# A change to a kernel

A Trainium2 kernel in raw Bass. Each change is traced through the code before it is run; then its result is given, and at the end why.

## The inputs

From the reference program:

~~~python
kernel_name = 'mk_prb_d1_jaxref_r4_63e233'
~~~

The reference program's inputs, by name, type and shape:

~~~text
L0_attn_hidden_states: float32 [8, 1024, 256]
L0_attn_Wq: float32 [256, 256]
L0_attn_Wk: float32 [256, 256]
L0_attn_Wv: float32 [256, 256]
L0_attn_Wo: float32 [256, 256]
L0_ffn_wqkv: float32 [2, 256, 1536]
L0_ffn_q_scale: float32 [2, 64]
L0_ffn_k_scale: float32 [2, 64]
L0_ffn_wo: float32 [2, 512, 256]
L0_ffn_ln_g: float32 [2, 256]
L0_ffn_ln_b: float32 [2, 256]
L0_ffn_w1: float32 [2, 256, 1364]
L0_ffn_b1: float32 [2, 1364]
L0_ffn_w2: float32 [2, 682, 256]
L0_ffn_b2: float32 [2, 256]
~~~

## The kernel

This version passes the check below. Parts that the changes do not touch are left out, as marked.

~~~python
from contextlib import ExitStack
import numpy as np
import concourse.bass as bass
from concourse import mybir
F32 = mybir.dt.float32
BF16 = mybir.dt.bfloat16
ALU = mybir.AluOpType
ACT = mybir.ActivationFunctionType
AX = mybir.AxisListType.X
P = 128
DIM = 256
KC = DIM // P
TILES = 8
SEQ = P * TILES
TH, TD = 16, 16
GROUPS, GH = 4, 4
VP = 32
VALUES = (slice(0, TD), slice(TD, VP))
# ... lines 19 to 24 stand in the diff
HID = 682
FB = 6
FLAST = HID - (FB - 1) * P
GATE_ROW = 64
HALF = P // 2
BAND = P + HALF
FULL = (FB - 1) * P
ENDS = GATE_ROW + FLAST
# ... lines 33 to 41 stand in the diff
            return ctx.enter_context(nc.sbuf_tensor(name, shape, dt))
        def sem(name):
            return ctx.enter_context(nc.semaphore("t_" + name))
        ps = ctx.enter_context(nc.psum_tensor("t_ps", [P, 8, 512], F32))
        RING = 3
        wqk_s = sb("wqk_s", [P, KC, 512])
        wv_s = sb("wv_s", [P, KC, TH * TD])
        wo_s = sb("two_s", [P, GROUPS // 2, DIM])
        causal_s = sb("causal_s", [P, 2 * P])
        earlier_s = sb("earlier_s", [TILES, TILES])
        eps_s = sb("eps_s", [P, 2])
# ... lines 53 to 58 stand in the diff
        xsum = sb("xsum", [P, KC, TILES])
        st = sb("t_st", [P, TILES, 6])
        mv = sb("t_mv", [P, TILES, 2])
# ... lines 62 to 68 stand in the diff
        weights = sb("weights", [P, RING * GH, 512])
        bsum = sb("bsum", [TILES, TH, VP])
        before = sb("before", [P, GROUPS, TILES])
        yT = sb("yT", [P, GROUPS, SEQ])
        den = sb("den", [P, SEQ])
        den_flat = sb("den_flat", [P, GH * SEQ // P])
# ... lines 75 to 80 stand in the diff
        var_ready = sem("var_ready")
        rstd_ready = sem("rstd_ready")
        xn_ready = sem("xn_ready")
# ... lines 84 to 89 left out
        high = sem("high")
        rest_ready = sem("rest_ready")
        mid = sem("mid")
# ... lines 93 to 98 stand in the diff
        before_ps = sem("before_ps")
        before_ready = sem("before_ready")
        score_ps = sem("score_ps")
        squared = sem("squared")
        diag = sem("diag")
        pv_done = sem("pv_done")
# ... lines 105 to 108 left out
        spread = sem("spread")
        y_group = sem("y_group")
        y_pair = sem("y_pair")
        den_ready = sem("den_ready")
        rden_ready = sem("rden_ready")
        y_tile = sem("y_tile")
        y_ready = sem("y_ready")
# ... lines 116 to 128 stand in the diff
            return 2 + 2 * (n % RING)
        def block_bank(m):
            return (4, 5, 2, 3)[m % 4]
        def by_parity(heads, odd):
            return heads.rearrange("p (a o h) d -> p a o h d", o=2, h=GH)[:, :, odd]
# ... lines 134 to 137 left out
        def _(sp):
            def load(b):
                sp.dma_start(xs[:, :, :], x[b].rearrange("(t p) d -> p t d", p=P)).then_inc(x_in, 16)
            def invert(b, g):
                i, row = b * (GROUPS - 1) + g, ONE[g % 2]
                sp.wait_ge(yT_ready, 2 * (b * GROUPS + g) + 2)
                sp.dma_start(den_flat[:, :], yT[row:P:VP, g, :]).then_inc(den_in, 16)
                sp.wait_ge(den_inverse, i + 1)
                if g >= 1:
                    sp.wait_ge(y_group, i)
                sp.dma_start(den[row:P:VP, :], den_flat[:, :]).then_inc(den_out, 16)
            def store_xn(b):
                sp.wait_ge(xn_ready, b * TILES + TILES)
                sp.dma_start(xn_d[b].rearrange("(t p) d -> p t d", p=P), xn[:, :, :]).then_inc(stored, 16)
            def store_xnT(b):
                sp.wait_ge(xnT_ready, b * TILES + TILES)
                sp.dma_start(xnT_d[b].rearrange("c p t -> p c t"), xnT[:, :, :]).then_inc(xnT_stored, 16)
            def store_attn(b):
                sp.wait_ge(ao_ready, b * TILES + TILES)
                sp.dma_start(attn_d[b].rearrange("(t p) d -> p t d", p=P), ao[:, :, :]).then_inc(stored if b + 1 < B else last_stored, 16)
            def store_parts(b, m):
                a, row, col = block_rows(m)
                if b >= 1 and m in (0, BLOCKS // 2):
                    for i in range(2):
                        sp.wait_ge(qkT_in[i], 16 * 2 * SLOTS * (2 * b))
                sp.wait_ge(low, b * BLOCKS + m + 1)
                sp.dma_start(parts_d[a, :, row:row + P, col:col + 512].rearrange("s r n -> r s n"), parts[:, m % PARTS, :, :])\
# ... lines 165 to 171 stand in the diff
                        sp.dma_start(qkT[g % 2][i * TD:(i + 1) * TD, a, :, :],
                                     parts_d[a, part, g * GH * TD:(g + 1) * GH * TD, :].rearrange("(h d) n -> d h n", d=TD))\
                            .then_inc(qkT_in[g % 2], 16)
            def heads(b):
                if b == 0:
                    sp.wait_ge(ones_set, 6 + 2 * TH)
# ... lines 178 to 190 left out
            for b in range(B):
# ... lines 192 to 202 left out
                if b < len(later):
                    sp.dma_start(*later[b]).then_inc(later_in, 16)
            sp.wait_ge(stored, 16 * (2 * B - 1))
            sp.wait_ge(xnT_stored, 16 * B)
        @block.gpsimd
        def _(pool):
# ... lines 209 to 214 stand in the diff
            pool.wait_ge(ones_set, 5)
            for h in range(TH):
                one = ONE[h // GH % 2]
                g.memset(vals[:, :, h, one:one + 1], 1.0).then_inc(ones_set, 1)
                g.memset(bsum[:, h, one:one + 1], float(P)).then_inc(ones_set, 1)
            g.memset(xnT[:, :, 0:1], 0.0).then_inc(ones_set, 1)
            def root(b):
                pool.wait_ge(var_ready, b + 1)
                g.tensor_tensor(rstd[:, :], ve[:, :], mhalf[:, :], ALU.pow).then_inc(rstd_ready, 1)
            def split(b):
# ... lines 225 to 243 stand in the diff
        def _(dve):
            v = nc.vector
# ... lines 246 to 256 left out
            def layer_norm(b, t):
# ... lines 258 to 261 left out
                v.tensor_scalar(xn[:, t, :], xs[:, t, :], mv[:, t, 0:1], rstd[:, t:t + 1],
                                ALU.subtract, ALU.mult).then_inc(xn_ready, 1)
            def invert_den(b, g):
                dve.wait_ge(den_in, 16 * (b * (GROUPS - 1) + g + 1))
                v.reciprocal(den_flat[:, :], den_flat[:, :]).then_inc(den_inverse, 1)
            def spread_den(b, g):
                dve.wait_ge(den_out, 16 * (b * (GROUPS - 1) + g + 1))
                v.stream_shuffle(den[:, :], den[:, :], [ONE[g % 2]] * 32).then_inc(spread, 1)
                dve.wait_ge(spread, 2 * (b * (GROUPS - 1) + g) + 1)
                v.tensor_scalar_mul(den[:, :], den[:, :], keep_s[:, g % 2:g % 2 + 1]).then_inc(spread, 1)
            def normalise(b, t):
                g, cols = GROUPS - 1, slice(t * P, (t + 1) * P)
                i, odd = b * TILES + t, g % 2
                if t == 0:
                    dve.wait_ge(yT_ready, 2 * (b * GROUPS + GROUPS))
                    dve.wait_ge(y_group, b * (GROUPS - 1) + g)
                else:
                    dve.wait_ge(y_tile, i)
                v.stream_shuffle(den[:, cols], yT[:, g, cols], [ONE[odd]] * 32).then_inc(den_ready, 1)
                dve.wait_ge(den_ready, i + 1)
                v.reciprocal(den[:, cols], den[:, cols]).then_inc(rden_ready, 1)
                dve.wait_ge(rden_ready, i + 1)
                v.scalar_tensor_tensor(yT[:, g, cols], yT[:, g, cols], keep_s[:, odd:odd + 1], den[:, cols], ALU.mult, ALU.mult)\
                    .then_inc(y_tile, 1)
                dve.wait_ge(y_tile, i + 1)
                v.tensor_tensor(yT[:, g, cols], yT[:, g - 1, cols], yT[:, g, cols], ALU.add).then_inc(y_ready, 1)
            def subtract_high(b, m):
                dve.wait_ge(high, b * BLOCKS + m + 1)
                if b >= 1 or m >= 2:
                    dve.wait_ge(low, b * BLOCKS + m - 1)
                v.tensor_tensor(rest[:, m % 2, :], ps[:, block_bank(m), :], parts[:, m % PARTS, 0, :], ALU.subtract).then_inc(rest_ready, 1)
            def project(b, last=None):
# ... lines 294 to 299 left out
                v.reduce_sum(xsum[:, :, :], xnT[:, :, 1:].rearrange("p c (t n) -> p c t n", n=P), AX).then_inc(xsum_ready, 1)
                if last is not None:
                    normalise(last, 3)
                for m in range(BLOCKS // 2, BLOCKS):
                    if last is not None:
                        normalise(last, m)
                    subtract_high(b, m)
            def attention(b, following):
                def add_before(g, half):
# ... lines 309 to 326 stand in the diff
                        add_before(g - 1, 1)
# ... lines 328 to 334 stand in the diff
                                tile_stats(following, t)
                        if g == 1:
                            variances(following)
                        if g % 2 and b >= len(later):
                            scale_tables((b - len(later)) * 2 + g // 2)
# ... lines 340 to 356 stand in the diff
                    dve.wait_ge(later_in, 16 * len(later))
                for t in range(2 * quarter, 2 * quarter + 2):
                    for l in range(LAYERS):
                        v.tensor_tensor(rot[:, t, l].rearrange("p a b d -> p (a b d)"), rot[:, t, l].rearrange("p a b d -> p (a b d)"),
                                        qks_s[:, l].rearrange("p a b d -> p (a b d)"), ALU.mult)
# ... lines 362 to 368 left out
            for b in range(B - 1):
                attention(b, b + 1)
                project(b + 1, b)
            attention(B - 1, None)
            for t in range(TILES):
                normalise(B - 1, t)
        @block.scalar
# ... lines 376 to 381 stand in the diff
                    act.wait_ge(xnT_stored, 16 * b)
                act.wait_ge(xnT_ps, b * TILES + t + 1)
                a.activation(xnT[:, :, 1 + t * P:1 + (t + 1) * P], ps[:, 2 + t % 2, 0:KC * P].rearrange("p (c n) -> p c n", c=KC),
                             ACT.Copy).then_inc(xnT_ready, 1)
            def copy_v(b, t):
                act.wait_ge(v_ps, b * TILES + t + 1)
                for odd in range(2):
# ... lines 389 to 394 stand in the diff
                elif t == 0:
                    act.wait_ge(stored, 16 * (2 * b + 2))
                act.wait_ge(ao_ps, b * TILES + t + 1)
# ... lines 398 to 403 stand in the diff
                    act.wait_ge(parts_out[0], 16 * (BLOCKS // 2) * (b + 1))
                act.wait_ge(qk_ps, b * BLOCKS + m + 1)
                a.activation(parts[:, m % PARTS, 0, :], ps[:, block_bank(m), :], ACT.Copy).then_inc(high, 1)
            def copy_mid(b, m):
                act.wait_ge(rest_ready, b * BLOCKS + m + 1)
                a.activation(parts[:, m % PARTS, 1, :], rest[:, m % 2, :], ACT.Copy).then_inc(mid, 1)
# ... lines 410 to 415 left out
            def copy_before(b):
                if b >= 1:
                    act.wait_ge(yT_ready, 2 * b * GROUPS)
# ... lines 419 to 424 left out
            def project(b, last=None):
# ... lines 426 to 446 left out
                copy_mid(b, BLOCKS - 1)
                if last is not None:
# ... lines 449 to 463 stand in the diff
                project(b + 1, b)
            attention(B - 1)
            for t in range(TILES):
                copy_out(B - 1, t)
        @block.tensor
        def _(pe):
            mm, tr = nc.tensor.matmul, nc.tensor.transpose
            pe.wait_ge(const_in, CONST_IN)
            def x_T(b, t):
# ... lines 473 to 475 left out
                for c in range(KC):
                    last = tr(ps[:, 2 + t % 2, c * P:(c + 1) * P], xn[:, t, c * P:(c + 1) * P], id_s[:, :])
                last.then_inc(xnT_ps, 1)
            def values(b, t):
                pe.wait_ge(xnT_ready, b * TILES + t + 1)
                if t >= 2:
# ... lines 482 to 487 stand in the diff
                f = a * TH * TD + row
                pe.wait_ge(xnT_ready, b * TILES + TILES)
                if m >= 4:
                    pe.wait_ge(rest_ready, b * BLOCKS + m - 3)
                for c in range(KC):
                    last = mm(ps[:, block_bank(m), :], wqk_s[:, c, f:f + P], xnT[:, c, 1 + col:1 + col + 512], start=(c == 0), stop=(c == KC - 1))
                last.then_inc(qk_ps, 1)
            def out_project(b, t):
                if t == 0:
                    pe.wait_ge(y_pair, b + 1)
# ... lines 498 to 515 left out
            def project(b, last_b=None):
# ... lines 517 to 530 left out
                    if last_b is not None:
                        out_project(last_b, m - 4)
                if last_b is not None:
# ... lines 534 to 585 stand in the diff
                project(b + 1, b)
# ... lines 587 to 597 stand in the diff
    with ExitStack() as ctx:
        def sb(name, shape, dt=F32):
            return ctx.enter_context(nc.sbuf_tensor(name, shape, dt))
        def sem(name):
            return ctx.enter_context(nc.semaphore("f_" + name))
# ... lines 603 to 606 left out
        ps = ctx.enter_context(nc.psum_tensor("f_ps", [P, 8, 512], F32))
# ... lines 608 to 694 left out
        score_ps = sem("score_ps")
# ... lines 696 to 724 left out
        MIDDLE, OWN, OLDEST, NEWEST = range(4)
        ROUNDS = PAIRS * TILES
        SLOTS = 4 * ROUNDS
# ... lines 728 to 760 left out
        def _(sp):
# ... lines 762 to 770 left out
            def load_residual(s, it):
                if s == 1 and it == ROUNDS - TILES:
                    sp.wait_ge(last_stored, 16)
# ... lines 774 to 780 left out
            def keep_k(step):
                n, s, l, it = step
                sp.wait_ge(score_ps, 4 * n + 4)
# ... lines 784 to 831 left out
            sp.dma_start(wo_s[:, :, :, :], wo).then_inc(wo_in, 16)
# ... lines 833 to 905 left out
        def _(dve):
# ... lines 907 to 914 left out
            def squares(step, a, sq_ready, normed, summed, done):
# ... lines 916 to 951 left out
            def normalise(step, q):
                n, s, l, it = step
                four = slice(4 * q, 4 * q + 4)
                dve.wait_ge(exped, 4 * n + 2 * q + 2)
                v.reciprocal(rsum[:, four], psum[:, four]).then_inc(rsum_ready, 1)
                dve.wait_ge(rsum_ready, 2 * n + q + 1)
                for h in range(4 * q, 4 * q + 4):
                    last = v.tensor_scalar_mul(chances(h), chances(h), rsum[:, h:h + 1])
                    if h % 2:
                        last.then_inc(prob, 1)
# ... lines 962 to 1048 left out
        def _(act):
# ... lines 1050 to 1082 left out
            def copy_qT(step):
                n, s, l, it = step
                act.wait_ge(qT_ps, n + 1)
                a.activation(qT[:, :, :], ps[:, QT, :].rearrange("p (c n) -> p c n", n=P), ACT.Copy).then_inc(qT_ready, 1)
# ... lines 1087 to 1093 left out
            def copy_pT(step):
                n, s, l, it = step
                for i in range(3):
                    act.wait_ge(pT_ps, 3 * n + i + 1)
                    a.activation(pT[:, 4 * i:4 * i + 4, :].rearrange("p a n -> p (a n)"), ps[:, i, :], ACT.Copy).then_inc(pT_ready, 1)
            def copy_oT(step):
                n, s, l, it = step
                act.wait_ge(oT_ps, n + 1)
                a.activation(oT[:, :, :].rearrange("p (z y) n -> p y z n", y=2),
                             ps[:, OT:OT + 2, 0:2 * P].rearrange("p y (z n) -> p y z n", n=P), ACT.Copy).then_inc(oT_ready, 1)
            def gelus(step):
# ... lines 1105 to 1107 left out
                for j in range(FB):
                    if j % 2 == 0:
                        act.wait_ge(up_ps, 3 * n + j // 2 + 1)
                    if j < FB - 1:
                        last = a.activation(act_u[:, j, :], ps[:, UP[j // 2], (j % 2) * 256 + P:(j % 2) * 256 + 2 * P], ACT.Gelu,
                                            bias=b1_s[:, l, 1, j:j + 1])
                    else:
                        last = a.activation(act_u[0:FLAST, j, :], ps[GATE_ROW:GATE_ROW + FLAST, UP[j // 2], 256:256 + P], ACT.Gelu,
                                            bias=b1_s[GATE_ROW:GATE_ROW + FLAST, l, 1, j:j + 1])
# ... lines 1117 to 1146 left out
        def _(pe):
            mm, tr = nc.tensor.matmul, nc.tensor.transpose
            def x_T(step):
# ... lines 1150 to 1154 left out
                tr(ps[:, XT, P:2 * P], xmid[s][:, it % 2, 0:P], id_s[:, :]).then_inc(xT_ps, 1)
# ... lines 1156 to 1173 left out
            def scores(step, att, ffn, p):
                n, s, l, it = step
                if p == 0 and n == 0:
                    pe.wait_ge(zeroed, ZEROED)
                if p == 0:
                    pe.wait_ge(kT_ready, n + 1)
                    pe.wait_ge(qT_ready, n + 1)
                if p == 0 and not att and some(n):
                    pe.wait_ge(pT_ready, 3 * n)
                if p == 2 and ffn:
                    pe.wait_ge(x2_ready, ffn[0] + 1)
                for k in range(2):
                    middle, corner = k * 256 + k * HALF, k * 256 + (1 - k) * P
                    for q in (p, p + 1):
                        h = PAIRS_OF_HEADS[q][k]
                        r = slice(h % 2 * HD, h % 2 * HD + HD)
                        for half in range(2):
                            rows = slice(half * HALF, half * HALF + HALF)
                            mm(ps[rows, SCORES[q], middle:middle + P], qT[r, h // 2, rows], kT[s][l][r, h // 2, HALF:HALF + P],
                               start=True, stop=True)
                    for q in (p, p + 1):
                        h = PAIRS_OF_HEADS[q][k]
                        r = slice(h % 2 * HD, h % 2 * HD + HD)
                        for half in range(2):
                            rows = slice(half * HALF, half * HALF + HALF)
                            last = mm(ps[rows, SCORES[q], corner:corner + HALF], qT[r, h // 2, rows],
                                      kT[s][l][r, h // 2, half * BAND:half * BAND + HALF], start=True, stop=True)
                        if k == 1:
                            last.then_inc(score_ps, 1)
# ... lines 1203 to 1214 left out
            def attend(step):
                n, s, l, it = step
                pe.wait_ge(v_ready, n + 1)
                pe.wait_ge(v_placed[s][l], 32 * it + 32)
                def place_of(h):
                    return slice(h % 2 * HD, h % 2 * HD + HD), OT + h // 2 % 2, h // 4 * P
                for h in range(HEADS):
                    if h in (0, 2):
                        pe.wait_ge(pT_ready, 3 * n + h // 2 + 1)
                    part, bank, c = place_of(h)
                    mm(ps[part, bank, c:c + P], vw[s][l][:, MIDDLE, h * HD:(h + 1) * HD], pT[:, h, :], start=(h < 4), stop=False,
                       skip_group_check=True)
                pe.wait_ge(pT_ready, 3 * n + 3)
                for four in range(2):
                    for half in range(2):
                        for k in range(4):
                            h = 4 * four + (0, 2, 1, 3)[k]
                            part, bank, c = place_of(h)
                            r = slice(h // 2 % 2 * HALF, h // 2 % 2 * HALF + HALF)
                            vals = OLDEST if half == 0 else NEWEST if h // 2 % 2 == 0 else OWN
                            last = mm(ps[part, bank, c + half * HALF:c + half * HALF + HALF], vw[s][l][r, vals, h * HD:(h + 1) * HD],
                                      pT[r, HEADS + 2 * four + h % 2, half * HALF:half * HALF + HALF], start=False, stop=(half == 1),
                                      skip_group_check=True)
                last.then_inc(oT_ps, 1)
# ... lines 1239 to 1313 left out
def transformer_constants():
    half = np.arange(0, HD, 2, dtype=np.float32)
# ... lines 1316 to 1333 left out
def program(nc, B, d, xn_d, attn_d, parts_d, xnT_d, out):
    with ExitStack() as ctx:
        wqkv_s = ctx.enter_context(nc.sbuf_tensor("wqkv_s", [P, LAYERS, KC, 3 * INNER], F32))
        id_s = ctx.enter_context(nc.sbuf_tensor("id_s", [P, P], F32))
        ao = ctx.enter_context(nc.sbuf_tensor("ao", [P, TILES, DIM], F32))
        rot = ctx.enter_context(nc.sbuf_tensor("rot", [P, TILES, LAYERS, 2, 2, HD], F32))
        qks_s = ctx.enter_context(nc.sbuf_tensor("qks_s", [P, LAYERS, 2, 2, HD], F32))
        masks_s = ctx.enter_context(nc.sbuf_tensor("masks_s", [P, 2, 2 * P + 1], F32))
        last_stored = ctx.enter_context(nc.semaphore("last_stored"))
# ... lines 1343 to 1349 stand in the diff
    return w.reshape(-1, P, w.shape[-1]).transpose(1, 0, 2)
def kernel(**inputs):
    import concourse.bacc as _bacc
    from concourse.bass_utils import run_bass_kernel_spmd as _run
    a = {k: np.asarray(v) for k, v in inputs.items()}
    x = a["L0_attn_hidden_states"]
    B = x.shape[0]
# ... lines 1357 to 1372 left out
    arrays = {
# ... lines 1374 to 1380 left out
        "b1": b1.reshape(LAYERS, 2, FB, P).transpose(3, 0, 1, 2),
        "w2": w2.reshape(LAYERS, FB, P, DIM).transpose(2, 0, 1, 3),
        "ln": ln.reshape(LAYERS, 2, KC, P).transpose(3, 0, 1, 2),
        "scales": scales,
        "ident": np.eye(P, dtype=np.float32),
# ... lines 1386 to 1391 stand in the diff
    nc = _bacc.Bacc("TRN2", target_bir_lowering=False, num_devices=1)
    d = {k[:-5]: nc.dram_tensor(k, v.shape, mybir.dt.from_np(v.dtype), kind="ExternalInput").ap() for k, v in arrays.items()}
    out = nc.dram_tensor("out_dram", x.shape, F32, kind="ExternalOutput").ap()
    xn_d = nc.dram_tensor("xn_dram", x.shape, F32).ap()
    attn_d = nc.dram_tensor("attn_dram", x.shape, F32).ap()
    parts_d = nc.dram_tensor("parts_dram", (2, 3, TH * TD, SEQ), BF16).ap()
    xnT_d = nc.dram_tensor("xnT_dram", (B, KC, P, 1 + SEQ), F32).ap()
    program(nc, B, d, xn_d, attn_d, parts_d, xnT_d, out)
    return _run(nc, [arrays], core_ids=[0]).results[0]["out_dram"]
~~~

## The check

Each version is built for the chip and then run in the instruction-level simulator with its race detector on. The run must end, and the outputs must be finite and agree with the reference within bounds. A version can fail by a data race, a semaphore race, a deadlock, NaN or inf, wrong values, a read of memory that it has not written, or a refusal by the build. The simulator fills memory that was never written with NaN and refuses most reads of bytes that still belong to an earlier tile. The race detector takes semaphore waits and drains, with what follows from them, as order. Queue order serves between TensorE's matmuls and transposes, except in the row-tile case below; on another engine it does not order a compute instruction's write after an earlier compute instruction's read, whatever the distance. It also counts as data races, when nothing orders them, two engines on one PSUM bank and 32-partition quadrant, reads included; two matmuls from different row tiles of one tiling mode into one bank and quadrant; and two Pool instructions in which different Q7 cores both read or both write the same 16 partitions, the cores being counted from each operand's start partition. A wait on an engine's compute instruction covers its earlier compute instructions. Most reads of SBUF or PSUM bytes last written under another tensor's name are refused, padding included.

## Change 1, to the kernel above

~~~diff
--- before.py
+++ after.py
@@ -19,6 +19,10 @@
 ONE = (TD, 0)
 SLOTS = 6
 SW = SLOTS * TD
+PAST = TILES // 2
+FORMS = P + VP
+PAIRS_IJ = [(i, j) for i in range(TD) for j in range(i + 1, TD)]
+ROW_PAIRS, ROW_SQUARES, ROW_LINEAR, ROW_ONE = 0, len(PAIRS_IJ), len(PAIRS_IJ) + TD, len(PAIRS_IJ) + 2 * TD
 TEPS = 32 * 1e-12
 LAYERS, HEADS, HD = 2, 8, 64
 INNER = HEADS * HD
@@ -33,9 +37,8 @@
 UPW = 2 * FULL + ENDS
 LN_EPS = 1e-5
 Q_SLOTS, K_SLOTS = (0, 0, 0, 1, 1, 2), (0, 1, 2, 0, 1, 0)
-STEPS = [[(0, 0, 0)], [(0, 1, 0)], [(1, 0, P), (3, 0, 0)], [(1, 1, 0)], [(2, 0, 2 * P), (6, 1, 0)], [(2, 1, 0)], [(3, 1, 0)], [(4, 1, 0)],
-         [(5, 1, P), (7, 1, 0)]]
-def taylor_block(nc, B, x, wqk, wv, wo, ident, causal, earlier, eps_rows, keep_rows, later, xn_d, attn_d, parts_d, xnT_d,
+STEPS = [[(0, 0, 0)], [(4, 1, 0)], [(1, 0, P), (3, 0, 0)], [(2, 0, 2 * P), (6, 1, 0)], [(5, 1, P), (7, 1, 0)]]
+def taylor_block(nc, B, x, wqk, wv, wo, ident, causal, earlier, eps_rows, keep_rows, forms, own_head, later, xn_d, attn_d, parts_d, xnT_d,
                  id_s, ao, rot, qks_s, last_stored):
     with ExitStack() as ctx:
         def sb(name, shape, dt=F32):
@@ -53,6 +56,11 @@
         keep_s = sb("keep_s", [P, 2])
         four_s = sb("four_s", [P, 1])
         mhalf = sb("mhalf", [P, TILES])
+        forms_s = sb("forms_s", [SW, FORMS], BF16)
+        own_s = sb("own_s", [P, P + 1])
+        zero_s = sb("zero_s", [P, 1])
+        krows = sb("krows", [P, GROUPS, PAST, GH, TD])
+        ksum = sb("ksum", [P, PAST * GH])
         xs = sb("xs", [P, TILES, DIM])
         xn = sb("xn", [P, TILES, DIM])
         xnT = sb("xnT", [P, KC, 1 + SEQ])
@@ -62,7 +70,15 @@
         ve = sb("t_ve", [P, TILES])
         rstd = sb("t_rstd", [P, TILES])
         PARTS = 6
-        parts = sb("parts", [P, PARTS, 3, 512], BF16)
+        shared = sb("shared", [P, PARTS, 3, 256])
+        parts = shared[:, :, :, :].bitcast(BF16)
+        space = shared[:, 2:6].rearrange("p a s n -> p (a s n)")
+        psi = space[:, 0:PAST * GH * FORMS].rearrange("p (th f) -> p th f", f=FORMS)
+        rest_w = space[:, PAST * GH * FORMS:PAST * GH * FORMS + 512]
+        small = shared[:, 0].rearrange("p s n -> p (s n)")
+        state_T = small[:, 0:FORMS]
+        state_main = small[:, FORMS:FORMS + P]
+        state_rest = small[:, FORMS + P:FORMS + 2 * P]
         rest = sb("rest", [P, 2, 512])
         vals = sb("vals", [P, TILES, TH, VP])
         qkT = [sb(f"qkT{i}", [SW, 2, GH, SEQ], BF16) for i in range(2)]
@@ -75,6 +91,7 @@
         const_in = sem("const_in")
         later_in = sem("later_in")
         ones_set = sem("ones_set")
+        forms_set = sem("forms_set")
         x_in = sem("x_in")
         stored = sem("stored")
         stats = sem("stats")
@@ -93,6 +110,14 @@
         low = sem("low")
         parts_out = [sem(f"parts_out{i}") for i in range(2)]
         qkT_in = [sem(f"qkT_in{i}") for i in range(2)]
+        krows_ready = sem("krows_ready")
+        pairs_ready = sem("pairs_ready")
+        ksum_ready = sem("ksum_ready")
+        psi_rest = sem("psi_rest")
+        state_ps = sem("state_ps")
+        state_kept = sem("state_kept")
+        turned_ps = sem("turned_ps")
+        state_ready = sem("state_ready")
         xsum_ready = sem("xsum_ready")
         bsum_ps = sem("bsum_ps")
         bsum_ready = sem("bsum_ready")
@@ -116,13 +141,21 @@
         ao_ps = sem("ao_ps")
         ao_ready = sem("ao_ready")
         consts = [(wqk_s[:, :, :], wqk), (wv_s[:, :, :], wv), (wo_s[:, :, :], wo), (id_s[:, :], ident),
-                  (causal_s[:, :], causal), (earlier_s[:, :], earlier), (eps_s[:, :], eps_rows), (keep_s[:, :], keep_rows)]
+                  (causal_s[:, :], causal), (earlier_s[:, :], earlier), (eps_s[:, :], eps_rows), (keep_s[:, :], keep_rows),
+                  (rest[0:SW, 0, 0:FORMS], forms), (own_s[:, :], own_head)]
         CONST_IN = 16 * len(consts)
         NS = len(STEPS)
+        AS = NS + 1
         BLOCKS = 8
-        DIAGONALS = {0: [(0, P)], 2: [(0, 2 * P)], 4: [(0, P), (2 * P, P)], 7: [(0, P)], 8: [(0, 2 * P)]}
-        DIAG_STEPS = list(DIAGONALS)
-        LAST_STEP = [max(i for i, step in enumerate(STEPS) if any(h == half for j, h, o in step)) for half in range(2)]
+        UNITS = [(kind, i, pair) for kind, i, pair in
+                 [("near", i, pair) for i in range(NS) for pair in range(2)] + [("state", NS, 0)] +
+                 [("past", NS, pair) for pair in range(2)] + [("rest", NS, 0)]]
+        NU = len(UNITS)
+        SQUARES = NU - 1
+        def squares_to(n):
+            return n // NU * SQUARES + sum(kind != "state" for kind, i, pair in UNITS[:n % NU])
+        DIAGONALS = {0: [(0, P)], 1: [(0, P)], 2: [(0, 2 * P)], 3: [(0, P), (2 * P, P)], 4: [(0, 2 * P)]}
+        LAST_STEP = [3, AS - 1]
         def first_column(j, half):
             return max(0, P * j - 512 * half)
         def unit_bank(n):
@@ -165,7 +198,7 @@
                     .then_inc(parts_out[m // (BLOCKS // 2)], 16)
             def load_heads(b, g):
                 if g >= 2 or b >= 1:
-                    sp.wait_ge(score_ps, (b * GROUPS + g - 1) * 2 * NS)
+                    sp.wait_ge(score_ps, (b * GROUPS + g - 1) * SQUARES)
                 sp.wait_ge(parts_out[g // 2], 16 * (BLOCKS // 2) * (b + 1))
                 for a, slots in enumerate((Q_SLOTS, K_SLOTS)):
                     for i, part in enumerate(slots):
@@ -209,6 +242,7 @@
             g = nc.gpsimd
             g.memset(mhalf[:, :], -0.5).then_inc(ones_set, 1)
             g.memset(four_s[:, :], 4.0).then_inc(ones_set, 1)
+            g.memset(zero_s[:, :], 0.0)
             g.memset(vals[:, :, :, :], 0.0).then_inc(ones_set, 1)
             g.memset(den[:, :], 1.0).then_inc(ones_set, 1)
             g.memset(bsum[:, :, :], 0.0).then_inc(ones_set, 1)
@@ -225,19 +259,41 @@
                 for m in range(BLOCKS):
                     pool.wait_ge(mid, b * BLOCKS + m + 1)
                     g.tensor_tensor(parts[:, m % PARTS, 2, :], rest[:, m % 2, :], parts[:, m % PARTS, 1, :], ALU.subtract).then_inc(low, 1)
-            def normalise(b):
-                for n in range(GROUPS - 1):
-                    pool.wait_ge(spread, 2 * (b * (GROUPS - 1) + n) + 2)
-                    g.tensor_tensor(yT[:, n, :], yT[:, n, :], den[:, :], ALU.mult).then_inc(y_group, 1)
-                    if n == 1:
-                        pool.wait_ge(y_group, b * (GROUPS - 1) + 2)
-                        g.tensor_tensor(yT[:, 1, :], yT[:, 0, :], yT[:, 1, :], ALU.add).then_inc(y_pair, 1)
-                    if n == 0 and b + 1 < B:
-                        root(b + 1)
+            def normalise(b, n):
+                pool.wait_ge(spread, 2 * (b * (GROUPS - 1) + n) + 2)
+                g.tensor_tensor(yT[:, n, :], yT[:, n, :], den[:, :], ALU.mult).then_inc(y_group, 1)
+                if n == 1:
+                    pool.wait_ge(y_group, b * (GROUPS - 1) + 2)
+                    g.tensor_tensor(yT[:, 1, :], yT[:, 0, :], yT[:, 1, :], ALU.add).then_inc(y_pair, 1)
+            def pairs(b, group):
+                if group == 0:
+                    pool.wait_ge(krows_ready, PAST * (b + 1))
+                    for half in parts_out:
+                        pool.wait_ge(half, 16 * (BLOCKS // 2) * (b + 1))
+                if b or group:
+                    pool.wait_ge(state_ps, b * GROUPS + group)
+                k = krows[:, group].rearrange("p t h d -> p (t h) d")
+                o = ROW_PAIRS
+                for i in range(TD - 1):
+                    width = TD - 1 - i
+                    last = g.tensor_tensor(psi[:, :, o:o + width], k[:, :, i:i + 1].to_broadcast([P, PAST * GH, width]),
+                                           k[:, :, i + 1:TD], ALU.mult)
+                    o += width
+                last.then_inc(pairs_ready, 1)
+            def attention(b):
+                pairs(b, 0)
+                pairs(b, 1)
+                if b + 1 < B:
+                    root(b + 1)
+                pairs(b, 2)
+                normalise(b, 0)
+                pairs(b, 3)
+                normalise(b, 1)
+                normalise(b, 2)
             root(0)
             split(0)
             for b in range(B):
-                normalise(b)
+                attention(b)
                 if b + 1 < B:
                     split(b + 1)
         @block.vector
@@ -309,18 +365,50 @@
                     tiles = slice(half * TILES // 2, (half + 1) * TILES // 2)
                     if g == 0 and half == 0:
                         dve.wait_ge(before_ready, b + 1)
-                    dve.wait_ge(pv_done, (b * GROUPS + g) * NS + LAST_STEP[half] + 1)
+                    dve.wait_ge(pv_done, (b * GROUPS + g) * AS + LAST_STEP[half] + 1)
                     v.tensor_tensor(yT[:, g, half * 512:(half + 1) * 512].rearrange("p (t n) -> p t n", n=P),
                                     ps[:, half, :].rearrange("p (t n) -> p t n", n=P),
                                     before[:, g, tiles].unsqueeze(2).to_broadcast([P, TILES // 2, P]), ALU.add).then_inc(yT_ready, 1)
                 def mask_diagonals(g, i):
-                    w = GH * (i % RING)
-                    dve.wait_ge(squared, ((b * GROUPS + g) * NS + i) * 2 + 2)
+                    w = GH * ((g * AS + i) % RING)
+                    dve.wait_ge(squared, (b * GROUPS + g) * SQUARES + 2 * i + 2)
                     for o, width in DIAGONALS[i]:
                         a = weights[:, w:w + GH, o:o + width]
                         last = v.scalar_tensor_tensor(a, a, 16.0, causal_s[:, 0:width].unsqueeze(1).to_broadcast([P, GH, width]),
                                                       ALU.add, ALU.mult)
                     last.then_inc(diag, 1)
+                def keep_state(g):
+                    group = b * GROUPS + g
+                    dve.wait_ge(state_ps, group + 1)
+                    v.tensor_copy(state_T, ps[:, unit_bank(g * NU + 2 * NS), 0:FORMS]).then_inc(state_kept, 1)
+                def turn_state(g):
+                    group, bank = b * GROUPS + g, unit_bank(g * NU + 2 * NS) + 1
+                    dve.wait_ge(turned_ps, group + 1)
+                    if group:
+                        dve.wait_ge(pv_done, group * AS)
+                    v.tensor_copy(state_main, ps[:, bank, 0:P])
+                    v.tensor_tensor(state_rest, ps[:, bank, P:2 * P], own_s[:, 0:P], ALU.mult).then_inc(state_ready, 1)
+                def other_rows(g):
+                    group = b * GROUPS + g
+                    if g == 0:
+                        dve.wait_ge(krows_ready, PAST * (b + 1))
+                        for half in parts_out:
+                            dve.wait_ge(half, 16 * (BLOCKS // 2) * (b + 1))
+                    if group:
+                        dve.wait_ge(state_ps, group)
+                    k = krows[:, g].rearrange("p t h d -> p (t h) d")
+                    squares = psi[:, :, ROW_SQUARES:ROW_SQUARES + TD]
+                    v.tensor_copy(psi[:, :, ROW_LINEAR:ROW_LINEAR + TD], k)
+                    v.reduce_sum(ksum[:, :], k, AX).then_inc(ksum_ready, 1)
+                    dve.wait_ge(ksum_ready, 4 * group + 1)
+                    v.tensor_scalar_add(ksum[:, :], ksum[:, :], 1.0).then_inc(ksum_ready, 1)
+                    dve.wait_ge(ksum_ready, 4 * group + 2)
+                    v.scalar_tensor_tensor(squares, k, 2.0, ksum[:, :].unsqueeze(2).to_broadcast([P, PAST * GH, TD]), ALU.mult, ALU.subtract)\
+                        .then_inc(ksum_ready, 1)
+                    v.tensor_scalar(psi[:, :, ROW_ONE:FORMS], ksum[:, :].unsqueeze(2).to_broadcast([P, PAST * GH, FORMS - ROW_ONE]),
+                                    -1.0 / (FORMS - ROW_ONE), 3.0 / (FORMS - ROW_ONE), ALU.mult, ALU.add).then_inc(ksum_ready, 1)
+                    dve.wait_ge(ksum_ready, 4 * group + 4)
+                    v.tensor_tensor(squares, squares, k, ALU.mult).then_inc(psi_rest, 1)
                 for g in range(GROUPS):
                     mask_diagonals(g, 0)
                     if g >= 1:
@@ -328,7 +416,9 @@
                     if following is not None and g == 0:
                         for t in range(4):
                             tile_stats(following, t)
-                    mask_diagonals(g, 2)
+                    mask_diagonals(g, 1)
+                    if g == 0:
+                        other_rows(0)
                     if following is not None:
                         if g == 0:
                             for t in range(4, TILES):
@@ -340,17 +430,21 @@
                         if g >= 2:
                             for t in range(2):
                                 layer_norm(following, (g - 2) * TILES // 2 + t)
-                    mask_diagonals(g, 4)
+                    mask_diagonals(g, 2)
                     if g >= 1:
                         invert_den(b, g - 1)
                     if following is not None and g >= 2:
                         for t in range(2, 4):
                             layer_norm(following, (g - 2) * TILES // 2 + t)
+                    mask_diagonals(g, 3)
+                    mask_diagonals(g, 4)
                     add_before(g, 0)
-                    mask_diagonals(g, 7)
-                    mask_diagonals(g, 8)
+                    keep_state(g)
                     if g >= 1:
                         spread_den(b, g - 1)
+                    turn_state(g)
+                    if g + 1 < GROUPS:
+                        other_rows(g + 1)
                 add_before(GROUPS - 1, 1)
             def scale_tables(quarter):
                 if quarter == 0:
@@ -376,6 +470,8 @@
         def _(act):
             a = nc.scalar
             act.wait_ge(const_in, CONST_IN)
+            a.activation(forms_s[:, :], rest[0:SW, 0, 0:FORMS], ACT.Copy).then_inc(forms_set, 1)
+            act.wait_ge(forms_set, 1)
             act.wait_ge(ones_set, 5 + 2 * TH)
             def copy_xT(b, t):
                 if t == 0 and b >= 1:
@@ -389,6 +485,9 @@
                     last = a.activation(by_parity(vals[:, t], odd)[:, :, :, VALUES[odd]],
                                         by_parity(ps[:, 6 + t % 2, 0:TH * TD].rearrange("p (h d) -> p h d", h=TH), odd), ACT.Copy)
                 last.then_inc(v_ready, 1)
+                if t < PAST:
+                    a.activation(krows[:, :, t, :, :], ps[:, 6 + t % 2, TH * TD:2 * TH * TD].rearrange("p (g h d) -> p g h d", h=GH, d=TD),
+                                 ACT.Copy).then_inc(krows_ready, 1)
             def copy_out(b, t):
                 if t == 0 and b == B - 1:
                     act.wait_ge(stored, 16 * (2 * b + 1))
@@ -398,6 +497,7 @@
                 a.activation(ao[:, t, :], ps[:, t % 2, 0:DIM], ACT.Copy).then_inc(ao_ready, 1)
             def copy_high(b, m):
                 if m == 0 and b >= 1:
+                    act.wait_ge(pv_done, b * GROUPS * AS)
                     for half in parts_out:
                         act.wait_ge(half, 16 * (BLOCKS // 2) * b)
                 if m == PARTS:
@@ -449,15 +549,25 @@
                     for t in range(3, TILES):
                         copy_out(last, t)
             def attention(b):
-                for s in range(GROUPS * NS):
-                    i = b * GROUPS * NS + s
-                    for pair in range(2):
-                        n = 2 * i + pair
-                        act.wait_ge(score_ps, n + 1)
-                        if i >= RING:
-                            act.wait_ge(pv_done, i - RING + 1)
-                        w, bank = GH * (s % RING) + 2 * pair, unit_bank(n)
-                        a.activation(weights[:, w:w + 2, :], ps[:, bank:bank + 2, :], ACT.Square, bias=four_s[:, :]).then_inc(squared, 1)
+                first = b * GROUPS * AS
+                for n in range(GROUPS * NU):
+                    kind, i, pair = UNITS[n % NU]
+                    s, bank = n // NU * AS + i, unit_bank(n)
+                    if kind == "state":
+                        continue
+                    act.wait_ge(score_ps, b * GROUPS * SQUARES + squares_to(n) + 1)
+                    if kind == "rest":
+                        if n // NU == 0:
+                            act.wait_ge(parts_out[1], 16 * (BLOCKS // 2) * (b + 1))
+                        if first + s >= AS:
+                            act.wait_ge(pv_done, first + s - AS + 1)
+                        a.activation(rest_w, ps[:, bank, :], ACT.Square, bias=own_s[:, P:P + 1]).then_inc(squared, 1)
+                    else:
+                        if pair == 0 and first + s >= RING:
+                            act.wait_ge(pv_done, first + s - RING + 1)
+                        w = GH * (s % RING) + 2 * pair
+                        a.activation(weights[:, w:w + 2, :], ps[:, bank:bank + 2, :], ACT.Square,
+                                     bias=four_s[:, :] if kind == "near" else zero_s[:, :]).then_inc(squared, 1)
             project(0)
             for b in range(B - 1):
                 attention(b)
@@ -482,6 +592,9 @@
                     pe.wait_ge(v_ready, b * TILES + t - 1)
                 for c in range(KC):
                     last = mm(ps[:, 6 + t % 2, 0:TH * TD], xnT[:, c, 1 + t * P:1 + (t + 1) * P], wv_s[:, c, :], start=(c == 0), stop=(c == KC - 1))
+                for c in range(KC if t < PAST else 0):
+                    last = mm(ps[:, 6 + t % 2, TH * TD:2 * TH * TD], xnT[:, c, 1 + t * P:1 + (t + 1) * P], wqk_s[:, c, TH * TD:2 * TH * TD],
+                              start=(c == 0), stop=(c == KC - 1))
                 last.then_inc(v_ps, 1)
             def heads(b, m):
                 a, row, col = block_rows(m)
@@ -534,52 +647,101 @@
                     for t in range(4, TILES):
                         out_project(last_b, t)
             def attention(b):
-                first = b * GROUPS * NS
+                def consumed(n):
+                    kind, i, pair = UNITS[n % NU]
+                    if kind == "state":
+                        pe.wait_ge(state_ready, b * GROUPS + n // NU + 1)
+                    else:
+                        pe.wait_ge(squared, b * GROUPS * SQUARES + squares_to(n) + 1)
+                def state(n):
+                    g = n // NU
+                    group, bank = b * GROUPS + g, unit_bank(n)
+                    pe.wait_ge(pairs_ready, group + 1)
+                    pe.wait_ge(psi_rest, group + 1)
+                    for j in range(PAST):
+                        for h in range(GH):
+                            last = mm(ps[h * VP:(h + 1) * VP, bank, 0:FORMS], vals[:, j, g * GH + h, :], psi[:, j * GH + h, :],
+                                      start=(j == 0), stop=(j == PAST - 1))
+                    last.then_inc(state_ps, 1)
+                def turn_state(g):
+                    bank = unit_bank(g * NU + 2 * NS) + 1
+                    pe.wait_ge(state_kept, b * GROUPS + g + 1)
+                    for r in range(0, P, VP):
+                        mm(ps[r:r + VP, bank, 0:P], state_T[:, r:r + VP], id_s[:, :], start=True, stop=True)
+                    for r in range(0, P, VP):
+                        last = mm(ps[r:r + VP, bank, P:2 * P], state_T[:, P:P + VP], id_s[:, :], start=True, stop=True)
+                    last.then_inc(turned_ps, 1)
                 def scores(n):
-                    s, pair = n // 2, n % 2
-                    g, step = s // NS, STEPS[s % NS]
+                    g, bank = n // NU, unit_bank(n)
+                    kind, i, pair = UNITS[n % NU]
                     if n >= RING:
-                        pe.wait_ge(squared, 2 * first + n - RING + 1)
+                        consumed(n - RING)
                     else:
                         pe.wait_ge(rest_ready, b * BLOCKS + BLOCKS)
                         pe.wait_ge(before_ready, b + 1)
-                    if s % NS == 0:
+                    if n % NU == 0:
                         pe.wait_ge(qkT_in[g % 2], 16 * 2 * SLOTS * (2 * b + g // 2 + 1))
+                    if b == 0 and n == 2 * NS + 1:
+                        pe.wait_ge(forms_set, 1)
+                    if kind == "state":
+                        state(n)
+                        return
+                    if kind == "rest":
+                        for h in range(GH):
+                            last = mm(ps[h * VP:(h + 1) * VP, bank, :], forms_s[:, P:P + VP], qkT[g % 2][:, 0, h, 512:2 * 512], start=True, stop=True)
+                        last.then_inc(score_ps, 1)
+                        return
                     for k in range(2):
                         h = 2 * pair + k
-                        for j, half, o in step:
+                        if kind == "past":
+                            for r in range(0, P, VP):
+                                last = mm(ps[r:r + VP, bank + k, :], forms_s[:, r:r + VP], qkT[g % 2][:, 0, h, 512:2 * 512], start=True, stop=True)
+                            continue
+                        for j, half, o in STEPS[i]:
                             c = first_column(j, half)
-                            last = mm(ps[:, unit_bank(n) + k, o:o + 512 - c], qkT[g % 2][:, 1, h, j * P:(j + 1) * P],
-                                      qkT[g % 2][:, 0, h, half * 512 + c:(half + 1) * 512], start=True, stop=True)
+                            for r in range(0, P, VP):
+                                last = mm(ps[r:r + VP, bank + k, o:o + 512 - c], qkT[g % 2][:, 1, h, j * P + r:j * P + r + VP],
+                                          qkT[g % 2][:, 0, h, half * 512 + c:(half + 1) * 512], start=True, stop=True)
                     last.then_inc(score_ps, 1)
-                def attend(s):
-                    g, i = s // NS, s % NS
-                    group = b * GROUPS + g
+                def attend(g, i):
+                    group, s = b * GROUPS + g, g * AS + i
                     if s == 0 and b >= 1:
                         pe.wait_ge(ao_ready, b * TILES)
                     if i < 2 and g >= 1:
                         pe.wait_ge(yT_ready, 2 * (group - 1) + i + 1)
-                    pe.wait_ge(squared, 2 * (first + s) + 2)
-                    if i in DIAGONALS:
-                        pe.wait_ge(diag, group * len(DIAG_STEPS) + DIAG_STEPS.index(i) + 1)
-                    for j, half, o in STEPS[i]:
-                        c = first_column(j, half)
+                    if i < NS:
+                        pe.wait_ge(squared, group * SQUARES + 2 * i + 2)
+                        pe.wait_ge(diag, group * len(DIAGONALS) + i + 1)
+                        for j, half, o in STEPS[i]:
+                            c = first_column(j, half)
+                            for h in range(GH):
+                                last = mm(ps[h * VP:(h + 1) * VP, half, c:512], vals[:, j, g * GH + h, :],
+                                          weights[:, GH * (s % RING) + h, o:o + 512 - c], start=(j in (0, PAST)),
+                                          stop=((j, half) == (2, 0)), skip_group_check=True)
+                    else:
+                        pe.wait_ge(squared, group * SQUARES + SQUARES)
+                        pe.wait_ge(state_ready, group + 1)
                         for h in range(GH):
-                            last = mm(ps[h * VP:(h + 1) * VP, half, c:512], vals[:, j, g * GH + h, :],
-                                      weights[:, GH * (i % RING) + h, o:o + 512 - c], start=(j == 0),
-                                      stop=((j, half) in ((2, 0), (7, 1))), skip_group_check=True)
+                            mm(ps[h * VP:(h + 1) * VP, 1, :], state_main[:, h * VP:(h + 1) * VP], weights[:, GH * (s % RING) + h, :],
+                               start=False, stop=False, skip_group_check=True)
+                        for h in range(GH):
+                            last = mm(ps[h * VP:(h + 1) * VP, 1, :], state_rest[:, h * VP:(h + 1) * VP], rest_w,
+                                      start=False, stop=True, skip_group_check=True)
                     last.then_inc(pv_done, 1)
-                units = 2 * GROUPS * NS
-                for n in range(RING):
-                    scores(n)
-                for s in range(GROUPS * NS):
-                    if 2 * s + RING < units:
-                        scores(2 * s + RING)
-                    if s >= 1:
-                        attend(s - 1)
-                    if 2 * s + RING + 1 < units:
-                        scores(2 * s + RING + 1)
-                attend(GROUPS * NS - 1)
+                units = GROUPS * NU
+                BEHIND = 4
+                last_of = {}
+                for n in range(units):
+                    kind, i, pair = UNITS[n % NU]
+                    last_of[n // NU, i] = n
+                ends = {n: step for step, n in last_of.items()}
+                for n in range(units + BEHIND):
+                    if n < units:
+                        scores(n)
+                    if n - BEHIND in ends:
+                        attend(*ends[n - BEHIND])
+                    if n % NU == 2 * NS + 1 and n < units:
+                        turn_state(n // NU)
             project(0)
             for b in range(B - 1):
                 attention(b)
@@ -587,11 +749,25 @@
             attention(B - 1)
             for t in range(TILES):
                 out_project(B - 1, t)
+def past_forms():
+    u = np.zeros((FORMS, TD), np.float32)
+    for f, (i, j) in enumerate(PAIRS_IJ):
+        u[f, i] = u[f, j] = 1.0
+    for i in range(TD):
+        u[ROW_SQUARES + i, i] = u[ROW_LINEAR + i, i] = 1.0
+    forms = np.zeros((SLOTS, TD, FORMS), np.float32)
+    for part in range(3):
+        forms[Q_SLOTS.index(part)] = u.T
+    k = np.arange(P)
+    own = np.zeros((P, P + 1), np.float32)
+    own[:, :P] = k[:, None] // VP == k[None, :] // VP
+    own[:, P] = np.where(P + k % VP >= ROW_LINEAR, 4.0, 0.0)
+    return forms.reshape(SW, FORMS), own
 def taylor_constants():
     k = np.arange(P)
     t = np.arange(TILES)
     causal = (k[:, None] <= k[None, :]).astype(np.float32)
-    earlier = 16.0 * (t[:, None] < t[None, :])
+    earlier = 16.0 * ((t[:, None] < t[None, :]) & (t[:, None] // PAST == t[None, :] // PAST))
     one = np.stack([k % VP == row for row in ONE], 1)
     return np.tile(causal, (1, 2)), earlier.astype(np.float32), np.where(one, TEPS, 0.0).astype(np.float32), np.where(one, 0.0, 1.0).astype(np.float32)
 def transformer_block(nc, PAIRS, x, xn_d, attn_d, xnT_d, wqkv_s, wo, w1, b1, w2, ln, id_s, rot, masks_s, last_stored, out):
@@ -1343,7 +1519,7 @@
         later = [(wqkv_s[:, :, :, :], d["wqkv"]), (rot[:, :, 0, :, :, :], d["rotary"]), (rot[:, :, 1, :, :, :], d["rotary"]),
                  (qks_s[:, :, :, :, :], d["scales"].partition_broadcast(P)), (masks_s[:, :, :], d["masks"])]
         taylor_block(nc, B, d["x"], d["t_wqk"], d["t_wv"], d["t_wo"], d["ident"], d["causal"], d["earlier"],
-                     d["eps_rows"], d["keep_rows"], later, xn_d, attn_d, parts_d, xnT_d, id_s, ao, rot, qks_s, last_stored)
+                     d["eps_rows"], d["keep_rows"], d["forms"], d["own_head"], later, xn_d, attn_d, parts_d, xnT_d, id_s, ao, rot, qks_s, last_stored)
         transformer_block(nc, B // 2, d["x"], xn_d, attn_d, xnT_d, wqkv_s, d["wo"], d["w1"], d["b1"], d["w2"], d["ln"], id_s, rot, masks_s,
                           last_stored, out)
 def chunked(w):
@@ -1386,6 +1562,8 @@
     }
     for name, c in zip(("causal", "earlier", "eps_rows", "keep_rows"), taylor_constants()):
         arrays[name] = c
+    for name, c in zip(("forms", "own_head"), past_forms()):
+        arrays[name] = c
     for name, c in zip(("rotary", "masks"), transformer_constants()):
         arrays[name] = c
     arrays = {f"{k}_dram": np.ascontiguousarray(v) for k, v in arrays.items()}
~~~

### Trace

1. Hunks in order.
   - Constants: PAST=4, FORMS=160, ROW_SQUARES=120, ROW_LINEAR=136, ROW_ONE=152; STEPS falls from ten to five.
   - Tensors: forms_s, own_s, zero_s, krows and ksum are new; `parts` becomes a view of `shared`, which also holds psi, rest_w, state_T, state_main and state_rest.
   - Semaphores: forms_set plus eight new ones. Two more constant loads, one landing in `rest`.
   - Schedule: UNITS, SQUARES, AS, DIAGONALS, LAST_STEP; load_heads counts in SQUARES.
   - Pool: zero_s memset, `pairs`, new attention order.
   - DVE: keep_state, turn_state, other_rows, new order.
   - ACT: forms copy, krows copy, wait in copy_high, unit loop.
   - PE: k rows in `values` (banks 6/7, columns 256:512), state, turn, 32-row score tiles, new attend.
   - Host: past_forms, halved `earlier`.

2. Views. `shared` has 768 floats per slot. psi takes 16*160=2560 floats and rest_w 512, together 3072, exactly slots 2 to 5. `small` uses 160+128+128=416 of 768 in slot 0. All share one tensor name.

3. Space, in bytes per partition. Taylor part:
   - wqk, wv, wo and causal 9216; earlier, eps, keep, four and mhalf 84; forms, own and zero 840; krows 4096; ksum 64.
   - xs and xn 16384; xnT 8200; xsum, st, mv, ve and rstd 384; shared 18432; rest 4096; vals 16384; qkT 32768; weights 24576; bsum 2048; before 128; yT 16384; den 4096; den_flat 128.
   - Sum 158308.
   
   Outer part: 24576+512+8192+16384+2048+2056=53768. Total 212076. The Trainium skill gives 224 KiB less 16 KiB scratch, or about 208 KiB. That leaves about 750, and rounding small tensors to 32 bytes costs under 200. It fits, narrowly.

4. Algebra. Past weight must be (s+4)²+16 = s²+8s+32. Pair rows give (qi+qj)²·ki·kj. Square rows carry k(2k−(K+1)), since `ksum` gains 1.0. Linear rows give (q+4)²k, leaving 16K too much. Eight one-rows give 16·8·(3−(K+1))/8 = 32−16K. The sum is right. Bias 4 starts at P+k%32 >= 136, as needed. `earlier` is limited to the same half, so the 16 is not counted twice.

5. Coverage. Step 2 fills 128:512 and 0:128; step 3 fills 256:512 and 0:256; step 4 fills 128:512 and 0:128. Each square reads 512 written columns. Half 1 starts at j=4 with c=0, so `start=(j in (0, PAST))` clears its full bank. Half 0 ends at step 3 and half 1 at step 5, matching LAST_STEP. Diagonal columns match these offsets.

6. Counts. NU=14, SQUARES=10+2+1=13, AS=6. For g=1, i=0, mask waits squared>=15, units 14 and 15. load_heads(0,2) waits score_ps>=13, so group 0 has finished with qkT[0]. The weights ring uses s%3 and 24 steps per batch divide by 3.

7. Banks. Unit 10 has bank 4, and turned data go to bank 5. scores(10) waited for unit 7, which used both. scores(13) reuses bank 4, and later units bank 5, only after `consumed(10)`, state_ready. Bank 4 is read by DVE while PE writes others. The two start=True writes of the turned bank never accumulate later, so the Trainium skill's cleared bits do no harm.

8. Could group g lock? On PE: n=11 issues scores(11), attend 3, then turn_state. DVE does masks 0 to 4, add_before (pv_done +4, met by attend 3), keep_state, spread_den, turn_state. Mask 4 needs unit 9, whose ACT slot needs attend 1, issued at n=7. turn_state needs group g−1's attend 5, issued at n=14g+3. scores(13) then gets state_ready. Pool: pairs(2) needs state 1, and normalise(0) follows; spread_den(1) in g=2 needs that y_group, which arrives. pairs(3) waits on state 2, with PE at n=38, and normalise(1) is needed only in g=3. The order in SP's omitted lines is not seen; the printed waits make no cycle.

9. psi reuse. Pool and DVE wait state_ps>=group before overwriting and write disjoint columns. For g=0 both wait krows_ready and both parts_out, so slots 0 and 2 to 5 have been stored. ACT's rest_w lies in slot 5, block 5, covered by parts_out[1]; for later groups pv_done covers the prior reader. copy_high at the next batch waits pv_done>=24b before writing parts.

10. state_T is rewritten after turned_ps; state_main and state_rest after pv_done>=group*6. DVE's ksum chain waits at +1, +2 and +4, and the last wait also covers its readers before the next group's reduce_sum.

11. Setup. `rest` is loaded under its own name and copied by ACT, after const_in. DVE's first subtract_high waits `high`, a later ACT instruction, so it comes after the read. PE waits forms_set before unit 11. zero_s precedes later Pool memsets that ACT awaits.

12. krows copy. `last.then_inc(v_ready, 1)` comes before the krows activation. Does values(2) overwrite bank 6 while ACT still reads krows tile 0? v_ready>=1 does not cover it. values(2) also waits xnT_ready>=3, on copy_xT(2); if ACT issues copy_v(0) before copy_xT(2), that wait covers the krows read. The ACT order is in the omitted lines 426 to 446. A one-tile stagger closes it; a two-tile stagger opens it. The printed code does not decide this.

13. krows rewritten in the next batch: PE's project follows its waits on pairs_ready and psi_rest of every group, so v_ps orders it. The old banks are free, since the last attend waited for all 13 squares.

14. Operands: Pool touches only SBUF, bf16 meets bf16 in forms products, and fp32 meets fp32 elsewhere. Score tiles start at 0/32/64/96.

15. Weighing: no certain fault was found. The riskiest access is the krows read of banks 6/7, closed by `pe.wait_ge(xnT_ready, b * TILES + t + 1)` under the usual stagger. If it is open, a data race would come first. The forecast is a pass.

Verdict before the run: it passes the check (chance of passing: 73 in 100).

### Result

The version failed with a data race.

~~~text
PsumBankConflict: PSUM bank conflict (core 0): PE WRITE(t_ps) and the earlier Activation READ(t_ps) both use PSUM bank 7, partitions 0-31, and nothing orders them: the earlier instruction is Activation instruction #21 and engine PE is only synchronized with Activation instructions through #20.
Prior Instruction I-3813 : ACT Activation out=[dt.float32@krows_set+192:[[1024, 128], [256, 4], [1, 64]]] in=[dt.float32@t_ps_set+3840:[[4096, 128], [1, 256]], 0, 1, 0] func=ActivationFunctionType.Copy  update:S[t_krows_ready]++1
Current Instruction I-5750 :  PE Matmult wait:S[t_v_ready]>=4 out=[dt.float32@t_ps_set+3584:[[4096, 128], [1, 256]]] in=[dt.float32@wv_s_set:[[512, 128], [1, 256]], dt.float32@xnT_set+641:[[2050, 128], [1, 128]]] start_tensor_calc=True stop_tensor_calc=False tile_size=(128, 128) tile_position=(0, 0) 
~~~

## Trying a fix

Step 12 found this. Bank 7 at t_ps+3840 with krows+192 is tile 3's key copy; the PE write reads xnT+641, tile 5, waiting `v_ready` >= 4. The key copy must precede that increment; reordering `copy_v` supplies this for every tile.

~~~diff
--- before.py
+++ after.py
@@ -482,11 +482,11 @@
             def copy_v(b, t):
                 act.wait_ge(v_ps, b * TILES + t + 1)
+                if t < PAST:
+                    a.activation(krows[:, :, t, :, :], ps[:, 6 + t % 2, TH * TD:2 * TH * TD].rearrange("p (g h d) -> p g h d", h=GH, d=TD),
+                                 ACT.Copy).then_inc(krows_ready, 1)
                 for odd in range(2):
                     last = a.activation(by_parity(vals[:, t], odd)[:, :, :, VALUES[odd]],
                                         by_parity(ps[:, 6 + t % 2, 0:TH * TD].rearrange("p (h d) -> p h d", h=TH), odd), ACT.Copy)
                 last.then_inc(v_ready, 1)
-                if t < PAST:
-                    a.activation(krows[:, :, t, :, :], ps[:, 6 + t % 2, TH * TD:2 * TH * TD].rearrange("p (g h d) -> p g h d", h=GH, d=TD),
-                                 ACT.Copy).then_inc(krows_ready, 1)
             def copy_out(b, t):
                 if t == 0 and b == B - 1:
~~~

With the key copy first, the wait on `v_ready` covers all three reads of the bank. `v_ps` still guards both copies, each semaphore keeps its count, and no wait or tensor is added, so neither a deadlock nor a space overrun comes from the patch. The remaining risk is a second fault in the state path or in a left-out wait that the early stop hid; the printed waits there appear sound. Chance of passing: 82 in 100.

The patched version passed the check.

The run confirms that moving the key copy ahead of the increment removes the reported conflict and that the check reports no other; the patched version was not run on a chip. The patch cures the fault. It gives up only the early release: `v_ready` now follows the key copy as well. A PE wait on `krows_ready` before the bank is reused would be another place to mend.

## Why change 1 failed

A wait on an engine's compute instruction covers its earlier compute instructions, not its later ones. The check counts two engines on one bank and quadrant as a conflict, even at disjoint columns, and so does the Trainium skill's PSUM page. Before the change the vals copy that carries `v_ready` was ACT's last read of the bank, so the PE's wait sufficed.

A chip is exposed too. The skill measured TensorE writes overlapping ScalarE reads at disjoint columns: PSUM_COLLISION and mostly wrong reads. Whether these two overlap on each execution was not run.

The trace in hindsight. Step 12 named the pair of instructions and the early `last.then_inc(v_ready, 1)`, then left the matter undecided. Step 15 closed it with `pe.wait_ge(xnT_ready, b * TILES + t + 1)` "under the usual stagger", an ACT order assumed and never established. Step 12 tried only tile 0 against `values(2)`; the reported pair is tile 3 against tile 5.

Printed code pointed the other way: `values` carries its own `v_ready` wait for t >= 2, which would be redundant if `xnT_ready` already ordered ACT's reads.

The message's numbering is likely explained by one forms copy, eight `copy_xT` and twelve `copy_v` instructions, 21 in all. That would put every `copy_xT` ahead of the `krows` read. Two harmless slips stand elsewhere. Step 1 says `STEPS` falls from ten to five, but the old list has nine entries. Step 14 says fp32 meets fp32 outside the forms products, but the near scores multiply bf16 `qkT` by bf16 `qkT`.

To carry over. When a change adds a reader of a PSUM bank, check that the next writer on another engine waits for it if both touch one 32-partition quadrant of the bank, even at other columns. Either the read comes, on its own engine, no later than the compute instruction or drain whose increment releases the bank, or another wait orders it before that writer. Do not replace that release by another semaphore whose order against the new read is only assumed.
